# A change to a kernel

A Trainium2 kernel in Tile for eight cores. Each change is traced through the code before it is run; then its result is given, and at the end why.

## The inputs

From the reference program:

~~~python
kernel_name = 'mk_prb_d1_jaxref_r4_321df6'
_drawn_inputs = setup_float32
def setup_float32(seed: int=0):
    np.random.seed(seed)
    _w = jnp.asarray
    def _L0_attn_setup():
        import jax, jax.numpy as jnp
        import numpy as np
        NUM_HEADS = 16
        ROPE_BASE = 10000.0
        def _rotate_half(x):
            half = x.shape[-1] // 2
            x1, x2 = (x[..., :half], x[..., half:])
            return jnp.concatenate((-x2, x1), axis=-1)
        def _rope_cos_sin(seq_len, dim, dtype):
            inv_freq = 1.0 / ROPE_BASE ** (jnp.arange(0, dim, 2, dtype=jnp.float32) / dim)
            t = jnp.arange(seq_len, dtype=jnp.float32)
            freqs = jnp.einsum('i,j->ij', t, inv_freq)
            emb = jnp.concatenate((freqs, freqs), axis=-1)
            return (emb.astype(dtype), None)
        key = jax.random.key(0)
        k1, k2, k3 = jax.random.split(key, 3)
        B, S, D = (4, 256, 512)
        return {'hidden_states': jax.random.normal(k1, (B, S, D), dtype=jnp.float32), 'w_qkv': jax.random.normal(k2, (3 * D, D), dtype=jnp.float32) * 0.02, 'b_qkv': jax.random.normal(k3, (3 * D,), dtype=jnp.float32) * 0.02}
    _L0_attn_in = _L0_attn_setup()
    def _L0_ffn_setup():
        import jax, jax.numpy as jnp
        import numpy as np
        GROUP_SIZE = 64
        def ternary_quant(w_fp32, g=GROUP_SIZE):
            w = w_fp32.astype(jnp.bfloat16)
            w_g = w.reshape(-1, g)
            scale = jnp.clip(jnp.mean(jnp.abs(w_g), axis=-1, keepdims=True), 1e-08, None)
            q = jnp.clip(jnp.round(w_g / scale), -1, 1)
            w_hat = (q * scale).reshape(w.shape)
            return w + jax.lax.stop_gradient(w_hat - w)
        def rms_norm(x):
            eps = jnp.finfo(x.dtype).eps.astype(jnp.float32)
            xf = x.astype(jnp.float32)
            inv = jax.lax.rsqrt(jnp.mean(xf * xf, axis=-1, keepdims=True) + eps)
            return (xf * inv).astype(x.dtype)
        key = jax.random.key(0)
        k1, k2, k3 = jax.random.split(key, 3)
        B, S, D = (2, 512, 512)
        H = 4 * D
        x = jax.random.normal(k1, (B, S, D), dtype=jnp.float32).astype(jnp.bfloat16)
        w_gate_up = jax.random.normal(k2, (2 * H, D), dtype=jnp.float32) * 0.02
        w_proj = jax.random.normal(k3, (D, H), dtype=jnp.float32) * 0.02
        return {'x': x, 'w_gate_up': w_gate_up, 'w_proj': w_proj}
    _L0_ffn_in = _L0_ffn_setup()
    _d = {'L0_attn_hidden_states': _L0_attn_in['hidden_states'], 'L0_attn_w_qkv': _L0_attn_in['w_qkv'], 'L0_attn_b_qkv': _L0_attn_in['b_qkv'], 'L0_ffn_w_gate_up': _L0_ffn_in['w_gate_up'], 'L0_ffn_w_proj': _L0_ffn_in['w_proj']}
    _x0 = _d['L0_attn_hidden_states']
    _d['L0_attn_hidden_states'] = jax.random.normal(jax.random.fold_in(jax.random.key(0), 1), (1, 4096, 512), dtype=_x0.dtype)
    del _x0
    return _d
def setup_float32(seed=0):
    import zlib
    import numpy as np
    out = dict(_drawn_inputs(seed))
    spreads = {}
    factors = {'L0_attn_w_qkv': 2.983, 'L0_attn_b_qkv': 3.284}
    for name, (base, spread) in spreads.items():
        noise = np.random.default_rng([zlib.crc32(name.encode()), seed]).standard_normal(out[name].shape)
        drawn = base * np.exp(spread * noise) if base else spread * noise
        out[name] = jnp.asarray(drawn.astype(out[name].dtype))
    for name, factor in factors.items():
        out[name] = (out[name] * factor).astype(out[name].dtype)
    return out
def setup_inputs():
    return {k: jnp.asarray(v).astype(jnp.bfloat16) for k, v in setup_float32(0).items()}
~~~

## The kernel

This version passes the check below.

~~~python
import math
import numpy as np
import concourse.bass as bass
from concourse import mybir
F32 = mybir.dt.float32
BF = mybir.dt.bfloat16
I32 = mybir.dt.int32
ALU = mybir.AluOpType
ACT = mybir.ActivationFunctionType
AX = mybir.AxisListType
ENG = mybir.EngineType
GROUPS = [list(range(8))]
EIGHT = ("core_a", "core_b", "hbm")
S, D, HD = 4096, 512, 32
SCALE = 1.0 / math.sqrt(HD)
TOP = 86.0
PAIR_LIMIT = (TOP / SCALE) ** 2 * 0.97
VS = 2.0 ** -20
L_LOW, L_HIGH, L_FLOOR = VS * math.exp(-50.0), VS * math.exp(TOP - 0.5), 1e-32
MAGIC = 12582912.0
LN_EPS = 1e-5
RMS_EPS = float(np.finfo(np.float32).eps)
def input_shard_spec():
    return {
        "L0_attn_w_qkv": (EIGHT, None),
        "L0_attn_b_qkv": (EIGHT,),
        "L0_ffn_w_gate_up": (EIGHT, None),
        "L0_ffn_w_proj": (None, EIGHT),
    }
def rope_tables():
    inv = 1.0 / 10000.0 ** (np.arange(0, HD, 2, dtype=np.float32) / HD)
    ang = np.arange(S, dtype=np.float32)[None, :] * inv.astype(np.float32)[:, None]
    cos, sin = np.cos(ang), np.sin(ang)
    c = np.concatenate([cos, cos], 0)
    s = np.concatenate([-sin, sin], 0)
    return np.tile(c, (4, 1)).astype(np.float32), np.tile(s, (4, 1)).astype(np.float32)
def kernel(tc, ins, outs):
    import ml_dtypes
    nc = tc.nc
    x = ins["L0_attn_hidden_states"]
    wqkv, bqkv = ins["L0_attn_w_qkv"], ins["L0_attn_b_qkv"]
    wgu_in, wp_in = ins["L0_ffn_w_gate_up"], ins["L0_ffn_w_proj"]
    out = outs[0]
    cosn, sinn = rope_tables()
    cos_d = nc.inline_tensor(cosn.astype(ml_dtypes.bfloat16), name="rope_cos")
    sin_d = nc.inline_tensor(sinn.astype(ml_dtypes.bfloat16), name="rope_sin")
    id_d = nc.inline_tensor(np.eye(128).astype(ml_dtypes.bfloat16), name="ident")
    bones_d = nc.inline_tensor(np.kron(np.eye(4), np.ones((32, 1))).astype(ml_dtypes.bfloat16), name="bones")
    PSUM = bass.MemoryType.PSUM
    with (
        tc.tile_pool(name="const", bufs=1) as cp,
        tc.tile_pool(name="work", bufs=2) as wk,
        tc.tile_pool(name="pp", bufs=6) as ppool,
        tc.tile_pool(name="psS", bufs=3, space=PSUM) as psS,
        tc.tile_pool(name="psV", bufs=1, space=PSUM) as psV,
        tc.tile_pool(name="psF", bufs=1, space=PSUM) as psF,
        tc.tile_pool(name="scratch", bufs=1, space=bass.MemoryType.DRAM) as dp,
    ):
        xT = [cp.tile([128, 8, 4, 128], BF, name=f"xT{i}") for i in range(4)]
        orecv = [xT[s // 2][:, 4 * (s % 2):4 * (s % 2) + 4].rearrange("p r k t -> p (r k t)").rearrange("p (r f) -> p r f", r=8)
                 for s in range(8)]
        wgu = cp.tile([128, 4, 8, 4, 128], BF, name="wgu")
        wp = cp.tile([128, 8, 2, 512], BF, name="wp")
        frecv = [cp.tile([128, 8, 64], BF, name=f"frecv{i}") for i in range(4)]
        fsend = [cp.tile([128, 8, 64], BF, name=f"fsend{i}") for i in range(4)]
        QK = cp.tile([128, S], BF, name="QK")
        KQ = cp.tile([128, S], BF, name="KQ")
        V = cp.tile([128, 32, 2, 33], BF, name="V")
        hT = cp.tile([128, 16, 512], BF, name="hT")
        xn, gu_raw, gu_q, guT = (hT[:, 4 * a:4 * a + 4, :] for a in range(4))
        mine = cp.tile([128, 4, 4, 128], BF, name="mine")
        xt = cp.tile([128, 4, 512], BF, name="xt")
        attn = cp.tile([128, 8, 256], BF, name="attn")
        qk_d = dp.tile([128, S], BF, name="qk_d")
        wp_raw = cp.tile([128, 4, 256], BF, name="wp_raw")
        wp_q = cp.tile([128, 4, 256], BF, name="wp_q")
        wpT = cp.tile([128, 2, 512], BF, name="wpT")
        ident = cp.tile([128, 128], BF, name="ident")
        bones = cp.tile([128, 4], BF, name="bones")
        wq_raw = cp.tile([128, 512], BF, name="wq_raw")
        wv_raw = cp.tile([64, 512], BF, name="wv_raw")
        wA = cp.tile([128, 4, 128], BF, name="wA")
        wV = cp.tile([128, 4, 64], BF, name="wV")
        bqk = cp.tile([128, 1], BF, name="bqk")
        bcol = cp.tile([128, 1], F32, name="bcol")
        bv = cp.tile([1, 64], BF, name="bv")
        bvrow = cp.tile([1, 512], BF, name="bvrow")
        mhalf = cp.tile([128, 4], F32, name="mhalf")
        cmask = cp.tile([128, 2, 128], F32, name="cmask")
        onesrow = cp.tile([1, 128], BF, name="onesrow")
        ones32 = cp.tile([128, 128], F32, name="ones32")
        ssacc = cp.tile([128, 512], F32, name="ssacc")
        rr = cp.tile([128, 4], F32, name="rr")
        rstd = cp.tile([128, 4], F32, name="rstd")
        kp = cp.tile([128, 2], F32, name="kp")
        run = cp.tile([128, 1], F32, name="run")
        lall = cp.tile([128, 64], F32, name="lall")
        gfin = cp.tile([128, 1], F32, name="gfin")
        cnt = cp.tile([128, 1], I32, name="cnt")
        order = tc.manual_schedule(engines={ENG.PE, ENG.Activation, ENG.SP})
        order.__enter__()
        early = tc.manual_schedule(engines={ENG.DVE, ENG.Pool})
        early.__enter__()
        pid = nc.sync.partition_id()
        nc.gpsimd.memset(mhalf[:], -0.5)
        x4 = x[0].rearrange("(i t) c -> t i c", i=4)
        nc.sync.dma_start(out=xt[:, 0, :], in_=x4[bass.ds(pid * 128, 128), 0, :])
        nc.sync.dma_start(out=xt[:, 1:4, :], in_=x4[bass.ds(pid * 128, 128), 1:4, :])
        nc.scalar.dma_start(out=ident[:], in_=id_d[:, :])
        wsrc = wqkv[:, :].rearrange("(h t d) c -> t h d c", h=2, t=3)
        for t in range(2):
            nc.scalar.dma_start(out=wq_raw[64 * t:64 * t + 64, :], in_=wsrc[t])
        nc.scalar.dma_start(out=wv_raw[:], in_=wsrc[2])
        cs = [None] * 4
        def load_cs(i):
            cs[i] = wk.tile([128, 2, 1024], BF, name="cs")
            nc.sync.dma_start(out=cs[i][:, 0, :], in_=cos_d[:, 1024 * i:1024 * i + 1024])
            nc.sync.dma_start(out=cs[i][:, 1, :], in_=sin_d[:, 1024 * i:1024 * i + 1024])
        with nc.allow_non_contiguous_dma(reason="bias columns"):
            bsrc = bqkv[:].rearrange("(h t d) -> t h d", h=2, t=3)
            for t in range(2):
                nc.gpsimd.dma_start(out=bqk[64 * t:64 * t + 64, :], in_=bsrc[t].unsqueeze(2))
            nc.gpsimd.dma_start(out=bv[:].rearrange("p (h d) -> p h d", h=2), in_=bsrc[2].unsqueeze(0))
        load_cs(0)
        warm = cp.tile([1, 1], F32, name="warm")
        nc.vector.memset(warm[:], 0.0)
        nc.scalar.activation(warm[:], warm[:], ACT.Exp)
        nc.vector.memset(onesrow[:], 1.0)
        nc.vector.memset(ones32[:], 1.0)
        nc.vector.memset(kp[:], 0.0)
        nc.vector.memset(run[:], 0.0)
        nc.vector.memset(gfin[:], 1.0)
        coll = tc.collective(
            replica_groups=GROUPS, sems=21,
            shared_outs=[*(t[:] for t in xT), wgu[:], wp[:], *(t[:] for t in frecv)])
        with coll as cc:
            def gather(sem, dst, src, dst_tile):
                inc = cc.remote_dma_broadcast_einops(dst, src, remote_sem=cc.sems[sem], repeat="R p f -> S p R f")
                cc.wait_inc(cc.sems[sem], inc, acquire=[dst_tile])
            tq = psS.tile([128, 4, 128], BF, name="tq", tag="S")
            for kd in range(4):
                nc.tensor.transpose(tq[:, kd, :], wq_raw[:, 128 * kd:128 * kd + 128], ident[:])
            tv = psS.tile([128, 4, 64], BF, name="tv", tag="S")
            for kd in range(4):
                nc.tensor.transpose(tv[:, kd, :], wv_raw[:, 128 * kd:128 * kd + 128], ident[0:64, 0:64])
            nc.scalar.copy(wA[:], tq[:])
            nc.scalar.activation(wV[:], tv[:], ACT.Copy, scale=VS)
            mvs = []
            def ln_stats(i):
                st = wk.tile([128, 6], F32, name="st")
                mv = wk.tile([128, 2], F32, name="mv", bufs=4)
                nc.vector.bn_stats(st[:], xt[:, i, :])
                nc.vector.bn_aggr(mv[:], st[:])
                nc.vector.tensor_scalar(mv[:, 1:2], mv[:, 1:2], LN_EPS, None, op0=ALU.add)
                nc.gpsimd.tensor_tensor(rstd[:, i:i + 1], mv[:, 1:2], mhalf[:, 0:1], op=ALU.pow)
                mvs.append(mv)
            def ln_apply(i):
                nc.vector.tensor_scalar(xn[:, i, :], xt[:, i, :], mvs[i][:, 0:1], rstd[:, i:i + 1],
                                        op0=ALU.subtract, op1=ALU.mult)
                tp = psS.tile([128, 4, 128], BF, name="tp", tag="S")
                for kd in range(4):
                    nc.tensor.transpose(tp[:, kd, :], xn[:, i, 128 * kd:128 * kd + 128], ident[:])
                nc.scalar.copy(mine[:, i, :, :], tp[:])
            def send_x(i):
                gather(i, xT[i][:].rearrange("p r k t -> p r (k t)"), mine[:, i, :, :].rearrange("p k t -> p (k t)"), xT[i][:])
            quant = {}
            def quant_a(key, raw, qt, n):
                g = n // 64
                src = raw.rearrange("p (g e) -> p g e", e=64)
                sc = cp.tile([128, g], F32, name=f"sc{key}")
                scb = cp.tile([128, g], BF, name=f"scb{key}")
                inv = cp.tile([128, g], F32, name=f"inv{key}")
                nc.vector.tensor_reduce(sc[:], src, axis=AX.X, op=ALU.add, apply_absolute_value=True)
                nc.vector.tensor_scalar(scb[:], sc[:], 1.0 / 64, 1e-8, op0=ALU.mult, op1=ALU.max)
                nc.vector.reciprocal(inv[:], scb[:])
                q = qt.rearrange("p (g e) -> p g e", e=64)
                nc.gpsimd.tensor_tensor(q, src, inv[:].unsqueeze(2).to_broadcast([128, g, 64]), op=ALU.mult)
                quant[key] = (qt, q, scb, g)
            def quant_b(key):
                qt, q, scb, g = quant[key]
                nc.vector.tensor_scalar(qt, qt, MAGIC, MAGIC, op0=ALU.add, op1=ALU.subtract)
                nc.vector.tensor_scalar(qt, qt, 1.0, -1.0, op0=ALU.min, op1=ALU.max)
                nc.gpsimd.tensor_tensor(q, q, scb[:].unsqueeze(2).to_broadcast([128, g, 64]), op=ALU.mult)
            def gu_send(m):
                tw = psF.tile([128, 4, 128], BF, name="tw", tag="F")
                for kd in range(4):
                    nc.tensor.transpose(tw[:, kd, :], gu_q[:, m, 128 * kd:128 * kd + 128], ident[:])
                dst = guT[:, m, :].rearrange("p (k t) -> p k t", k=4)
                nc.vector.tensor_copy(dst, tw[:])
                gather(4 + m, wgu[:, m].rearrange("p r k t -> p r (k t)"), guT[:, m, :], wgu[:, m])
            def wp_send():
                for hb in range(2):
                    tw = psF.tile([128, 4, 128], BF, name="tw", tag="F")
                    for m in range(4):
                        nc.tensor.transpose(tw[:, m, :], wp_q[:, m, 128 * hb:128 * hb + 128], ident[:])
                    nc.vector.tensor_copy(wpT[:, hb, :], tw[:].rearrange("p m t -> p (m t)"))
                gather(8, wp[:].rearrange("p r k t -> p r (k t)"), wpT[:].rearrange("p k t -> p (k t)"), wp[:])
            raws, qbs, sqs, mxs, shs, t1s, qks = {}, {}, {}, {}, {}, {}, {}
            def qk_mm(j, pool, tag, on_act=False):
                i, r0 = j // 2, 4 * (j % 2)
                if j % 2 == 0:
                    qbs[i] = wk.tile([128, 1024], BF, name="qb")
                    sqs[i] = wk.tile([128, 1024], BF, name="sq")
                    shs[i] = wk.tile([128, 1024], BF, name="sh", bufs=1)
                    t1s[i] = wk.tile([128, 1024], BF, name="t1", bufs=1)
                    raws[i] = wk.tile([128, 1024], BF, name="raw")
                c = slice(512 * (j % 2), 512 * (j % 2) + 512)
                ps = pool.tile([128, 512], F32, name="ps", tag=tag)
                for kd in range(4):
                    nc.tensor.matmul(ps[:], wA[:, kd, :], xT[i][:, r0:r0 + 4, kd, :], start=kd == 0, stop=kd == 3)
                if on_act:
                    nc.scalar.activation(qbs[i][:, c], ps[:], ACT.Identity, bias=bcol[:, 0:1])
                    nc.scalar.activation(sqs[i][:, c], ps[:], ACT.Square, bias=bcol[:, 0:1])
                else:
                    nc.vector.tensor_scalar(qbs[i][:, c], ps[:], bcol[:, 0:1], None, op0=ALU.add)
            def square(i, c0, c1):
                nc.gpsimd.tensor_tensor(sqs[i][:, c0:c1], qbs[i][:, c0:c1], qbs[i][:, c0:c1], op=ALU.mult)
            def rope_cos(i, c0, c1, eng):
                eng.tensor_tensor(t1s[i][:, c0:c1], qbs[i][:, c0:c1], cs[i][:, 0, c0:c1], op=ALU.mult)
            def rope_sh(i, c0, c1):
                nc.vector.stream_shuffle(shs[i][:, c0:c1], qbs[i][:, c0:c1], [(a + 16) % 32 for a in range(32)])
            def rope_sin(i, c0, c1):
                nc.vector.tensor_tensor(shs[i][:, c0:c1], shs[i][:, c0:c1], cs[i][:, 1, c0:c1], op=ALU.mult)
            def rope_add(i, c0, c1):
                dst = QK[:, c0:c1] if (i, c0) == (0, 0) else raws[i][:, c0:c1]
                nc.vector.tensor_tensor(dst, t1s[i][:, c0:c1], shs[i][:, c0:c1], op=ALU.add)
                if c1 == 1024:
                    if i + 2 < 4:
                        load_cs(i + 2)
                    if i == 0:
                        nc.sync.dma_start(out=qk_d[:, 0:512], in_=QK[:, 0:512])
                        nc.sync.dma_start(out=qk_d[:, 512:1024], in_=raws[0][:, 512:1024])
                        nc.sync.dma_start(out=wp_raw[:], in_=wp_in[:, :].rearrange("(m p) c -> p m c", p=128))
                    else:
                        nc.sync.dma_start(out=qk_d[:, 1024 * i:1024 * i + 1024], in_=raws[i][:])
            def swap(sl, eng):
                if eng is nc.scalar:
                    nc.scalar.copy(KQ[0:64, sl], QK[64:128, sl])
                    nc.scalar.copy(KQ[64:128, sl], QK[0:64, sl])
                else:
                    eng.tensor_copy(KQ[0:64, sl], QK[64:128, sl])
                    eng.tensor_copy(KQ[64:128, sl], QK[0:64, sl])
            def v_chunk(i, pool, tag, on_act=False):
                ps = pool.tile([128, 8, 64], F32, name="ps", tag=tag)
                nc.tensor.matmul(ps[:].rearrange("p r f -> p (r f)"), onesrow[:], bvrow[:], start=True, stop=False, skip_group_check=True)
                for r in range(8):
                    for kd in range(4):
                        nc.tensor.matmul(ps[:, r, :], xT[i][:, r, kd, :], wV[:, kd, :], start=False, stop=kd == 3, skip_group_check=True)
                dst, src = V[:, 8 * i:8 * i + 8, :, 0:32], ps[:].rearrange("p r (h d) -> p r h d", h=2)
                if on_act:
                    nc.scalar.copy(dst, src)
                else:
                    nc.vector.tensor_copy(dst, src)
            gates = {}
            def norm1(j):
                i = j // 2
                ps = psF.tile([4, 512], F32, name="ps", tag="F")
                nc.tensor.matmul(ps[:], bones[:], sqs[i][:, 512 * (j % 2):512 * (j % 2) + 512], start=True, stop=True)
                if j % 2 == 0:
                    mxs[i] = wk.tile([4, 8], BF, name="mx")
                b0 = 4 * (j % 2)
                nc.vector.tensor_reduce(mxs[i][:, b0:b0 + 4], ps[:].rearrange("p (b t) -> p b t", b=4), axis=AX.X, op=ALU.max)
            def norm2(i):
                n = 8
                ps = psF.tile([128, 4, n], F32, name="ps", tag="F")
                row = wk.tile([128, 4, n], F32, name="row")
                pre = wk.tile([128, 2, n + 1], F32, name="pre")
                pr = wk.tile([128, 2, n], F32, name="pr")
                rm = wk.tile([128, 1], F32, name="rm")
                gt = cp.tile([128, 1], F32, name=f"gt{i}")
                gates[i] = gt
                for a in range(4):
                    nc.tensor.matmul(ps[:, a, :], ident[0:4, a:a + 1].to_broadcast([4, 128]), mxs[i][:], start=True, stop=True)
                nc.vector.tensor_copy(row[:], ps[:])
                nc.vector.tensor_copy(pre[:, :, 0], kp[:])
                for h in range(2):
                    k = row[:, 2 + h, :]
                    nc.vector.tensor_tensor_scan(pre[:, h, 1:n + 1], k, k, kp[:, h:h + 1], op0=ALU.max, op1=ALU.max)
                nc.vector.tensor_tensor(pr[:], row[:, 0:2, :], pre[:, :, 0:n], op=ALU.mult)
                nc.vector.tensor_copy(kp[:], pre[:, :, n])
                nc.vector.tensor_reduce(rm[:], pr[:].rearrange("p h b -> p (h b)"), axis=AX.X, op=ALU.max)
                nc.vector.tensor_tensor(run[:], run[:], rm[:], op=ALU.max)
                nc.vector.tensor_scalar(gt[:], run[:], PAIR_LIMIT, None, op0=ALU.is_le)
            def gate_qk(i, c0, c1, eng):
                sl = slice(1024 * i + c0, 1024 * i + c1)
                raw = raws[i][:, c0:c1]
                nc.vector.tensor_scalar(QK[:, sl], raw, gates[i][:], None, op0=ALU.mult)
                eng.tensor_copy(KQ[0:64, sl], QK[64:128, sl])
                eng.tensor_copy(KQ[64:128, sl], QK[0:64, sl])
            gates_m1 = {}
            def ffn_gate(k):
                m, r = k // 4, k % 4
                ps = psF.tile([128, 512], F32, name="ps", tag="F")
                for kd in range(4):
                    nc.tensor.matmul(ps[:], wgu[:, m, r, kd, :], mine[:, :, kd, :], start=kd == 0, stop=kd == 3)
                gc = wk.tile([128, 512], F32, name="gc")
                nc.vector.tensor_copy(gc[:], ps[:])
                gates_m1[k] = gc
            def ffn_act(k):
                gc = gates_m1[k]
                th = wk.tile([128, 512], F32, name="th")
                nc.scalar.activation(th[:], gc[:], ACT.Tanh, scale=0.5)
                m1 = th
                nc.vector.scalar_tensor_tensor(m1[:], th[:], 1.0, gc[:], op0=ALU.add, op1=ALU.mult)
                gates_m1[k] = m1
            def ffn_up(k):
                m, r = k // 4, k % 4
                hi = 4 * r + m
                ps = psF.tile([128, 512], F32, name="ps", tag="F")
                for kd in range(4):
                    nc.tensor.matmul(ps[:], wgu[:, m, 4 + r, kd, :], mine[:, :, kd, :], start=kd == 0, stop=kd == 3)
                nc.vector.scalar_tensor_tensor(hT[:, hi, :], gates_m1[k][:], 0.5, ps[:], op0=ALU.mult, op1=ALU.mult)
                if k == 0:
                    nc.gpsimd.tensor_tensor(ssacc[:], hT[:, hi, :], hT[:, hi, :], op=ALU.mult)
                else:
                    hsq = wk.tile([128, 512], F32, name="hsq")
                    nc.gpsimd.tensor_tensor(hsq[:], hT[:, hi, :], hT[:, hi, :], op=ALU.mult)
                    nc.gpsimd.tensor_tensor(ssacc[:], ssacc[:], hsq[:], op=ALU.add)
            def ffn_ss():
                ps = psS.tile([128, 4], F32, name="ss", tag="S")
                for tt in range(4):
                    nc.tensor.matmul(ps[:, tt:tt + 1], ssacc[:, 128 * tt:128 * tt + 128], ones32[:, 0:1], start=True, stop=True)
                ssm = wk.tile([128, 4], F32, name="ssm")
                nc.vector.tensor_scalar(ssm[:], ps[:], 1.0 / 2048, RMS_EPS, op0=ALU.mult, op1=ALU.add)
                nc.gpsimd.tensor_tensor(rr[:], ssm[:], mhalf[:], op=ALU.pow)
            proj_ps = {}
            def ffn_proj(tt, part):
                if part == 0:
                    proj_ps[tt] = psF.tile([128, 512], F32, name="ps", tag="F")
                ps = proj_ps[tt]
                for m in range(4 * part, 4 * part + 4):
                    nc.tensor.matmul(ps[:], hT[:, m, 128 * tt:128 * tt + 128], wp[:, m // 2, m % 2, :], start=m == 0, stop=m == 15)
                if part == 3:
                    nc.vector.scalar_tensor_tensor(fsend[tt][:], ps[:].rearrange("p (s f) -> p s f", s=8), rr[:, tt:tt + 1],
                                                   xt[:, tt, :].rearrange("p (s f) -> p s f", s=8), op0=ALU.mult, op1=ALU.add)
                    inc = cc.remote_dma_broadcast_einops(frecv[tt][:], fsend[tt][:], remote_sem=cc.sems[9 + tt], rearrange="R p S f -> S p R f")
                    cc.wait_inc(cc.sems[9 + tt], inc, acquire=[frecv[tt][:]])
            units = []
            for s in range(8):
                units += [(s, "A", 4 * s), (s, "B", 4 * s + 1), (s, "C", 4 * s + 2)]
                units += [(s, "full", kb) for kb in range(4 * s)]
            n_units = len(units)
            last = {u[0]: n for n, u in enumerate(units)}
            probs = {}
            def segs(u):
                s, kind, kb = u
                if kind in ("full", "A"):
                    return [(kb, 0, 0)]
                if kind == "B":
                    return [(kb, 1, 0), (kb + 2, 3, 384)]
                return [(kb, 2, 0)]
            def scores(ns, after_first=None):
                tiles = {}
                for n in ns:
                    u = units[n]
                    s = u[0]
                    g = 64 * (n % 2)
                    kt, qt = (KQ, QK) if g == 0 else (QK, KQ)
                    ps = psS.tile([128, 2, 512], F32, name="sc", tag="S")
                    tiles[n] = ps
                    for h in range(2):
                        p0 = g + 32 * h
                        for kb, qb, col in segs(u):
                            w = 128 * (4 - qb)
                            nc.tensor.matmul(ps[:, h, col:col + w], kt[p0:p0 + 32, 128 * kb:128 * kb + 128],
                                             qt[p0:p0 + 32, 512 * s + 128 * qb:512 * s + 512],
                                             start=True, stop=True, tile_position=(p0, 0))
                for n in ns:
                    u = units[n]
                    ps = tiles[n]
                    if u[1] != "full":
                        with tc.high_priority(offset=80):
                            for kb, qb, col in segs(u):
                                blk = ps[:, :, col:col + 128]
                                nc.vector.scalar_tensor_tensor(blk, blk, TOP / SCALE, cmask[:], op0=ALU.min, op1=ALU.add)
                                w = 128 * (4 - qb)
                                if s == 0 and w > 128:
                                    rest = ps[:, :, col + 128:col + w]
                                    nc.vector.tensor_scalar(rest, rest, TOP / SCALE, None, op0=ALU.min)
                    P = ppool.tile([128, 2, 512], BF, name="P")
                    w = 256 if u[1] == "C" else 512
                    nc.scalar.activation(P[:, :, 0:w], ps[:, :, 0:w], ACT.Exp, scale=SCALE)
                    probs[n] = P
                    if after_first is not None:
                        after_first()
                        after_first = None
            acc = {}
            def pv(n):
                u = units[n]
                s = u[0]
                P = probs.pop(n)
                first = s not in acc
                if first:
                    acc[s] = psV.tile([128, 4, 2, 33], F32, name="acc")
                a = acc[s]
                done = n == last[s]
                for kb, qb0, col in segs(u):
                    for h in range(2):
                        for qb in range(qb0, 4):
                            c = col + 128 * (qb - qb0)
                            nc.tensor.matmul(a[:, qb, h, :], P[:, h, c:c + 128], V[:, kb, h, :],
                                             start=first, stop=(done and h == 1 and qb == 3), skip_group_check=True)
                            first = False
                if s == 7 and u[1] == "C":
                    nc.vector.tensor_copy(lall[:, 56:64].rearrange("p (q h) -> p q h", q=4), a[:, :, :, 32])
                if done:
                    av = wk.tile([128, 4, 2, 33], F32, name="av")
                    with tc.high_priority(offset=120):
                        nc.vector.tensor_copy(av[:], a[:])
                    l = av[:, :, :, 32]
                    if s < 7:
                        nc.vector.tensor_copy(lall[:, 8 * s:8 * s + 8].rearrange("p (q h) -> p q h", q=4), l)
                    rl = wk.tile([128, 4, 2, 1], F32, name="rl")
                    nc.vector.tensor_scalar(rl[:, :, :, 0], l, L_FLOOR, None, op0=ALU.max)
                    nc.vector.reciprocal(rl[:], rl[:])
                    if s == 7:
                        nc.vector.tensor_scalar(rl[:], rl[:], gfin[:], None, op0=ALU.mult)
                    nc.vector.tensor_tensor(attn[:, s, :].rearrange("p (q h d) -> p q h d", q=4, h=2), av[:, :, :, 0:32],
                                            rl[:].to_broadcast([128, 4, 2, 32]), op=ALU.mult)
            def flag():
                lm = wk.tile([128, 2], F32, name="lm")
                nc.vector.tensor_reduce(lm[:, 0:1], lall[:], axis=AX.X, op=ALU.min)
                nc.vector.tensor_reduce(lm[:, 1:2], lall[:], axis=AX.X, op=ALU.max)
                nc.vector.tensor_scalar(lm[:, 0:1], lm[:, 0:1], L_LOW, None, op0=ALU.is_lt)
                nc.vector.tensor_scalar(lm[:, 1:2], lm[:, 1:2], L_HIGH, None, op0=ALU.is_gt)
                nv = wk.tile([1, 1], F32, name="nv")
                nc.vector.tensor_scalar(nv[:], run[0:1, :], PAIR_LIMIT, None, op0=ALU.is_gt)
                ps = psF.tile([128, 1], F32, name="ps", tag="F")
                nc.tensor.matmul(ps[:], ones32[:], lm[:, 0:1], start=True, stop=False)
                nc.tensor.matmul(ps[:], ones32[:], lm[:, 1:2], start=False, stop=False)
                nc.tensor.matmul(ps[:], ones32[0:1, :], nv[:], start=False, stop=True)
                nc.vector.tensor_copy(cnt[:], ps[:])
                nc.vector.tensor_scalar(gfin[:], ps[:], 0.5, None, op0=ALU.is_lt)
            def safe_path():
                qa = hT[0:32].rearrange("p (h a) b -> p h (a b)", h=2)
                ka = wp[0:32].rearrange("p (h a) k b -> p h (a k b)", h=2)
                flat = wgu[:].rearrange("p m r k t -> p (m r k t)")
                sc = flat[:, 0:8192].bitcast(F32)
                P = flat[:, 8192:12288]
                PT = flat[:, 12288:16384].rearrange("p (k t) -> p k t", k=32)
                for h in range(2):
                    nc.sync.dma_start(out=qa[:, h, :], in_=qk_d[32 * h:32 * h + 32, :])
                    nc.sync.dma_start(out=ka[:, h, :], in_=qk_d[64 + 32 * h:96 + 32 * h, :])
                kidx = mine[:].rearrange("p i k t -> p (i k t)").bitcast(F32)
                mk = xt[:].rearrange("p i c -> p (i c)").bitcast(F32)
                qidx = wk.tile([128, 4], F32, name="qidx", bufs=1)
                nc.gpsimd.iota(kidx, pattern=[[1, 1024]], base=0, channel_multiplier=0, allow_small_or_imprecise_dtypes=True)
                nc.gpsimd.iota(qidx[:], pattern=[[-1024, 4]], base=0, channel_multiplier=1, allow_small_or_imprecise_dtypes=True)
                av_ = attn[:].rearrange("p s f -> p (s f)")
                with tc.For_i(0, 32, 1) as qb:
                    for h in range(2):
                        p0 = 32 * h
                        for c in range(4):
                            ps = psS.tile([128, 2, 512], F32, name="sc", tag="S")
                            for e in range(2):
                                k0 = 1024 * c + 512 * e
                                nc.tensor.matmul(ps[:, e, :], qa[:, h, bass.ds(qb * 128, 128)], ka[:, h, k0:k0 + 512], start=True, stop=True)
                            nc.vector.tensor_scalar(mk, kidx, qidx[:, c:c + 1], -1e30, op0=ALU.is_gt, op1=ALU.mult)
                            nc.vector.scalar_tensor_tensor(sc[:, 1024 * c:1024 * c + 1024], ps[:].rearrange("p e f -> p (e f)"), SCALE,
                                                           mk, op0=ALU.mult, op1=ALU.add)
                        mxr = wk.tile([128, 1], F32, name="mxr")
                        nc.vector.tensor_reduce(mxr[:], sc, axis=AX.X, op=ALU.max)
                        nc.vector.tensor_scalar(mxr[:], mxr[:], -1.0, None, op0=ALU.mult)
                        nc.scalar.activation(P, sc, ACT.Exp, bias=mxr[:])
                        for c in range(4):
                            tp = psS.tile([128, 8, 128], BF, name="tp", tag="S")
                            for e in range(8):
                                nc.tensor.transpose(tp[:, e, :], P[:, 1024 * c + 128 * e:1024 * c + 128 * e + 128], ident[:])
                            nc.vector.tensor_copy(PT[:, 8 * c:8 * c + 8, :], tp[:])
                        o = psF.tile([128, 33], F32, name="o", tag="F")
                        for k in range(32):
                            nc.tensor.matmul(o[:], PT[:, k, :], V[:, k, h, :], start=k == 0, stop=k == 31)
                        rl = wk.tile([128, 1], F32, name="rlf")
                        nc.vector.reciprocal(rl[:], o[:, 32:33])
                        nc.vector.tensor_scalar(av_[:, bass.ds(qb * 64 + p0, 32)], o[:, 0:32], rl[:], None, op0=ALU.mult)
                    nc.vector.tensor_scalar(qidx[:], qidx[:], 128.0, None, op0=ALU.add)
                nc.vector.tensor_tensor(frecv[3][:, 4:8, :], frecv[3][:, 4:8, :], attn[:, 7, :].rearrange("p (q f) -> p q f", q=4), op=ALU.add)
            def finish(s):
                i, r0 = s // 2, 4 * (s % 2)
                fin = wk.tile([128, 256], BF, name="fin", bufs=5)
                nc.vector.tensor_tensor(fin[:].rearrange("p (q f) -> p q f", q=4), attn[:, s, :].rearrange("p (q f) -> p q f", q=4),
                                        frecv[i][:, r0:r0 + 4, :], op=ALU.add)
                gather(12 + 1 + s, orecv[s], fin[:], orecv[s])
            def store(s):
                with nc.allow_non_contiguous_dma(reason="128-byte runs"):
                    for qb in range(4):
                        r = 512 * s + 128 * qb
                        nc.sync.dma_start(out=out[0, r:r + 128, :].rearrange("p (r f) -> p r f", r=8),
                                          in_=orecv[s][:, :, 64 * qb:64 * qb + 64])
            scratch = psS.tile([128, 512], F32, name="scratch", tag="S")
            def qa_(m):
                quant_a(f"g{m}", gu_raw[:, m, :], gu_q[:, m, :], 512)
            touch = dp.tile([2, 8], BF, name="touch")
            ln_stats(0)
            nc.gpsimd.memset(V[:, :, :, 32:33], VS)
            nc.gpsimd.memset(cmask[:], 0.0)
            nc.gpsimd.affine_select(out=cmask[:], in_=cmask[:], pattern=[[0, 2], [1, 128]], compare_op=ALU.is_ge,
                                    fill=-1.0e5, base=0, channel_multiplier=-1)
            ln_apply(0)
            ln_stats(1)
            send_x(0)
            nc.sync.dma_start(out=touch[0:1, :], in_=mine[0:1, 0, 0, 0:8])
            nc.sync.dma_start(out=bones[:], in_=bones_d[:, :])
            load_cs(1)
            ln_stats(2)
            ln_apply(1)
            send_x(1)
            ln_stats(3)
            ln_apply(2)
            nc.vector.tensor_copy(bcol[:], bqk[:])
            nc.vector.tensor_scalar(bvrow[:].rearrange("p (r f) -> p r f", r=8), bv[:].unsqueeze(1).to_broadcast([1, 8, 64]), VS, None, op0=ALU.mult)
            ln_apply(3)
            send_x(2)
            for _ in range(4):
                nc.tensor.matmul(scratch[:], ident[:], mine[:, 0, :, :], start=True, stop=True)
            send_x(3)
            qk_mm(0, psS, "S", True)
            qk_mm(1, psS, "S", True)
            rope_cos(0, 0, 512, nc.vector)
            rope_sh(0, 0, 512)
            rope_sin(0, 0, 512)
            rope_add(0, 0, 512)
            nc.sync.dma_start(out=touch[1:2, :], in_=QK[0:1, 0:8])
            nc.sync.dma_start(out=gu_raw, in_=wgu_in[:, :].rearrange("(m p) c -> p m c", p=128))
            swap(slice(0, 512), nc.vector)
            rope_cos(0, 512, 1024, nc.vector)
            v_chunk(0, psS, "S", True)
            scores([0, 1])
            rope_sh(0, 512, 1024)
            rope_sin(0, 512, 1024)
            rope_add(0, 512, 1024)
            early.__exit__(None, None, None)
            norm1(0)
            norm1(1)
            qa_(0)
            quant_b("g0")
            norm2(0)
            scores([2])
            gate_qk(0, 512, 1024, nc.vector)
            qk_mm(2, psF, "F", True)
            pv(0)
            pv(1)
            rope_sh(1, 0, 512)
            rope_cos(1, 0, 512, nc.vector)
            qk_mm(3, psF, "F", True)
            rope_sin(1, 0, 512)
            rope_add(1, 0, 512)
            norm1(2)
            rope_sh(1, 512, 1024)
            rope_cos(1, 512, 1024, nc.vector)
            qa_(1)
            def step1():
                norm1(3)
                rope_sin(1, 512, 1024)
                rope_add(1, 512, 1024)
                quant_b("g1")
                qa_(2)
            def step2():
                norm2(1)
                gate_qk(1, 0, 1024, nc.vector)
            def step3():
                quant_b("g2")
                qa_(3)
            def step4():
                quant_b("g3")
            main = {}
            aux = {}
            seq = []
            def qk_pair(i, part):
                if part == 0:
                    qk_mm(2 * i, psF, "F")
                    square(i, 0, 512)
                else:
                    qk_mm(2 * i + 1, psF, "F")
                    square(i, 512, 1024)
                    rope_sh(i, 0, 1024)
                    rope_cos(i, 0, 1024, nc.vector)
            def gate_pair(i):
                gate_qk(i, 0, 1024, nc.gpsimd)
            aux[1] = [step1]
            aux[2] = [step2]
            aux[3] = [step3]
            aux[4] = [step4]
            f = lambda a, b: [f"f{k}" for k in range(a, b)]
            plan = (["v1", "v2", "v3", "q4", "q5"] + f(0, 6) + ["q6", "q7"] + f(6, 10) + [""] + f(10, 16)
                    + ["p0", "p1", "p2", "p3"])
            for tok in plan:
                if not tok:
                    seq.append(("", 0, lambda: None))
                elif tok[0] == "p":
                    if tok == "p0":
                        aux.setdefault(len(seq) + 3, []).append(ffn_ss)
                    for part in range(4):
                        seq.append(("p", 0, lambda tt=int(tok[1]), part=part: ffn_proj(tt, part)))
                elif tok[0] == "q":
                    j = int(tok[1])
                    seq.append(("qk", j, lambda j=j: qk_pair(j // 2, j % 2)))
                elif tok[0] == "v":
                    seq.append(("v", int(tok[1]), lambda i=int(tok[1]): v_chunk(i, psF, "F")))
                else:
                    k = int(tok[1:])
                    seq.append(("gate", k, lambda k=k: ffn_gate(k)))
                    seq.append(("up", k, lambda k=k: ffn_up(k)))
            first_b = 1
            for a, (kind, j, f) in enumerate(seq):
                b = first_b + a
                main[b] = (kind, j, f)
                if kind == "qk" and j % 2:
                    i = j // 2
                    aux.setdefault(b + 1, []).append(lambda i=i: rope_sin(i, 0, 1024))
                    aux.setdefault(b + 1, []).append(lambda j=j: norm1(j - 1))
                    aux.setdefault(b + 2, []).append(lambda i=i: rope_add(i, 0, 1024))
                    aux.setdefault(b + 2, []).append(lambda j=j: norm1(j))
                    aux.setdefault(b + 3, []).append(lambda i=i: norm2(i))
                    aux.setdefault(b + 4, []).append(lambda i=i: gate_pair(i))
            aux.setdefault(2, []).append(lambda: gu_send(0))
            aux.setdefault(5, []).append(lambda: gu_send(1))
            aux.setdefault(7, []).append(lambda: gu_send(2))
            aux.setdefault(8, []).append(lambda: gu_send(3))
            aux.setdefault(14, []).append(wp_send)
            aux.setdefault(5, []).append(lambda: quant_a("p", wp_raw[:].rearrange("p m c -> p (m c)"), wp_q[:].rearrange("p m c -> p (m c)"), 1024))
            aux.setdefault(8, []).append(lambda: quant_b("p"))
            end_main = first_b + len(seq)
            pairs = [[2 * a + 1, 2 * a + 2] for a in range(1, (n_units + 1) // 2)]
            pairs = [[n for n in p if n < n_units] for p in pairs]
            queue = [2]
            checked = False
            sent = 0
            stored = 0
            pend_act = None
            flag_b = None
            for b, ns in enumerate(pairs, start=1):
                if pend_act is not None:
                    scores(ns, lambda k=pend_act: ffn_act(k))
                    pend_act = None
                else:
                    scores(ns)
                for f in aux.get(b, []):
                    f()
                for n in queue:
                    pv(n)
                    if units[n][0] == 7 and units[n][1] == "C":
                        flag_b = max(b + 1, end_main)
                queue = ns
                if b in main:
                    kind, j, f = main[b]
                    f()
                    if kind == "gate":
                        pend_act = j
                if flag_b == b:
                    flag()
                if not checked and flag_b is not None and b > flag_b and b >= end_main:
                    checked = True
                    cv = nc.values_load(cnt[0:1, 0:1], min_val=0, max_val=1000)
                    with tc.If(cv > 0):
                        safe_path()
                if checked and sent < 7:
                    finish(sent)
                    sent += 1
                    if sent - stored > 1:
                        store(stored)
                        stored += 1
            for n in queue:
                pv(n)
            while sent < 8:
                finish(sent)
                sent += 1
            while stored < 8:
                store(stored)
                stored += 1
            order.__exit__(None, None, None)
~~~

## The check

Each version is built for the chip and then run in the instruction-level simulator with its race detector on. The run must end, and the outputs must be finite and agree with the reference within bounds. A version can fail by a data race, a semaphore race, a deadlock, NaN or inf, wrong values, a read of memory that it has not written, or a refusal by the build. The simulator fills memory that was never written with NaN and refuses most reads of bytes that still belong to an earlier tile. Tile gives a tile its slot at its first write; tiles of one tag take their slots in the order in which the code first writes them, while other ready work may be reordered; a deadlock over slots is found when the kernel is built.

## Change 1, to the kernel above

~~~diff
--- before.py
+++ after.py
@@ -186,15 +186,17 @@
                 for kd in range(4):
                     nc.tensor.transpose(tw[:, kd, :], gu_q[:, m, 128 * kd:128 * kd + 128], ident[:])
                 dst = guT[:, m, :].rearrange("p (k t) -> p k t", k=4)
-                nc.vector.tensor_copy(dst, tw[:])
+                with tc.high_priority(offset=100):
+                    nc.vector.tensor_copy(dst, tw[:])
                 gather(4 + m, wgu[:, m].rearrange("p r k t -> p r (k t)"), guT[:, m, :], wgu[:, m])
-            def wp_send():
-                for hb in range(2):
-                    tw = psF.tile([128, 4, 128], BF, name="tw", tag="F")
-                    for m in range(4):
-                        nc.tensor.transpose(tw[:, m, :], wp_q[:, m, 128 * hb:128 * hb + 128], ident[:])
+            def wp_send(hb):
+                tw = psF.tile([128, 4, 128], BF, name="tw", tag="F")
+                for m in range(4):
+                    nc.tensor.transpose(tw[:, m, :], wp_q[:, m, 128 * hb:128 * hb + 128], ident[:])
+                with tc.high_priority(offset=100):
                     nc.vector.tensor_copy(wpT[:, hb, :], tw[:].rearrange("p m t -> p (m t)"))
-                gather(8, wp[:].rearrange("p r k t -> p r (k t)"), wpT[:].rearrange("p k t -> p (k t)"), wp[:])
+                if hb:
+                    gather(8, wp[:].rearrange("p r k t -> p r (k t)"), wpT[:].rearrange("p k t -> p (k t)"), wp[:])
             raws, qbs, sqs, mxs, shs, t1s, qks = {}, {}, {}, {}, {}, {}, {}
             def qk_mm(j, pool, tag, on_act=False):
                 i, r0 = j // 2, 4 * (j % 2)
@@ -212,7 +214,8 @@
                     nc.scalar.activation(qbs[i][:, c], ps[:], ACT.Identity, bias=bcol[:, 0:1])
                     nc.scalar.activation(sqs[i][:, c], ps[:], ACT.Square, bias=bcol[:, 0:1])
                 else:
-                    nc.vector.tensor_scalar(qbs[i][:, c], ps[:], bcol[:, 0:1], None, op0=ALU.add)
+                    with tc.high_priority(offset=100):
+                        nc.vector.tensor_scalar(qbs[i][:, c], ps[:], bcol[:, 0:1], None, op0=ALU.add)
             def square(i, c0, c1):
                 nc.gpsimd.tensor_tensor(sqs[i][:, c0:c1], qbs[i][:, c0:c1], qbs[i][:, c0:c1], op=ALU.mult)
             def rope_cos(i, c0, c1, eng):
@@ -259,7 +262,8 @@
                 if j % 2 == 0:
                     mxs[i] = wk.tile([4, 8], BF, name="mx")
                 b0 = 4 * (j % 2)
-                nc.vector.tensor_reduce(mxs[i][:, b0:b0 + 4], ps[:].rearrange("p (b t) -> p b t", b=4), axis=AX.X, op=ALU.max)
+                with tc.high_priority(offset=100):
+                    nc.vector.tensor_reduce(mxs[i][:, b0:b0 + 4], ps[:].rearrange("p (b t) -> p b t", b=4), axis=AX.X, op=ALU.max)
             def norm2(i):
                 n = 8
                 ps = psF.tile([128, 4, n], F32, name="ps", tag="F")
@@ -271,7 +275,8 @@
                 gates[i] = gt
                 for a in range(4):
                     nc.tensor.matmul(ps[:, a, :], ident[0:4, a:a + 1].to_broadcast([4, 128]), mxs[i][:], start=True, stop=True)
-                nc.vector.tensor_copy(row[:], ps[:])
+                with tc.high_priority(offset=100):
+                    nc.vector.tensor_copy(row[:], ps[:])
                 nc.vector.tensor_copy(pre[:, :, 0], kp[:])
                 for h in range(2):
                     k = row[:, 2 + h, :]
@@ -294,7 +299,8 @@
                 for kd in range(4):
                     nc.tensor.matmul(ps[:], wgu[:, m, r, kd, :], mine[:, :, kd, :], start=kd == 0, stop=kd == 3)
                 gc = wk.tile([128, 512], F32, name="gc")
-                nc.vector.tensor_copy(gc[:], ps[:])
+                with tc.high_priority(offset=100):
+                    nc.vector.tensor_copy(gc[:], ps[:])
                 gates_m1[k] = gc
             def ffn_act(k):
                 gc = gates_m1[k]
@@ -309,7 +315,8 @@
                 ps = psF.tile([128, 512], F32, name="ps", tag="F")
                 for kd in range(4):
                     nc.tensor.matmul(ps[:], wgu[:, m, 4 + r, kd, :], mine[:, :, kd, :], start=kd == 0, stop=kd == 3)
-                nc.vector.scalar_tensor_tensor(hT[:, hi, :], gates_m1[k][:], 0.5, ps[:], op0=ALU.mult, op1=ALU.mult)
+                with tc.high_priority(offset=100):
+                    nc.vector.scalar_tensor_tensor(hT[:, hi, :], gates_m1[k][:], 0.5, ps[:], op0=ALU.mult, op1=ALU.mult)
                 if k == 0:
                     nc.gpsimd.tensor_tensor(ssacc[:], hT[:, hi, :], hT[:, hi, :], op=ALU.mult)
                 else:
@@ -425,7 +432,7 @@
                 nc.vector.tensor_scalar(lm[:, 1:2], lm[:, 1:2], L_HIGH, None, op0=ALU.is_gt)
                 nv = wk.tile([1, 1], F32, name="nv")
                 nc.vector.tensor_scalar(nv[:], run[0:1, :], PAIR_LIMIT, None, op0=ALU.is_gt)
-                ps = psF.tile([128, 1], F32, name="ps", tag="F")
+                ps = psS.tile([128, 1], F32, name="fl", tag="S")
                 nc.tensor.matmul(ps[:], ones32[:], lm[:, 0:1], start=True, stop=False)
                 nc.tensor.matmul(ps[:], ones32[:], lm[:, 1:2], start=False, stop=False)
                 nc.tensor.matmul(ps[:], ones32[0:1, :], nv[:], start=False, stop=True)
@@ -482,11 +489,10 @@
                                         frecv[i][:, r0:r0 + 4, :], op=ALU.add)
                 gather(12 + 1 + s, orecv[s], fin[:], orecv[s])
             def store(s):
-                with nc.allow_non_contiguous_dma(reason="128-byte runs"):
-                    for qb in range(4):
-                        r = 512 * s + 128 * qb
-                        nc.sync.dma_start(out=out[0, r:r + 128, :].rearrange("p (r f) -> p r f", r=8),
-                                          in_=orecv[s][:, :, 64 * qb:64 * qb + 64])
+                ot = hT[:, 4 * (s % 4):4 * (s % 4) + 4, :]
+                nc.vector.tensor_copy(ot.rearrange("p q (r f) -> p q r f", r=8), orecv[s].rearrange("p r (q f) -> p q r f", q=4))
+                nc.sync.dma_start(out=out[0, 512 * s:512 * s + 512, :].rearrange("(q p) c -> p q c", q=4),
+                                  in_=ot)
             scratch = psS.tile([128, 512], F32, name="scratch", tag="S")
             def qa_(m):
                 quant_a(f"g{m}", gu_raw[:, m, :], gu_q[:, m, :], 512)
@@ -617,7 +623,8 @@
             aux.setdefault(5, []).append(lambda: gu_send(1))
             aux.setdefault(7, []).append(lambda: gu_send(2))
             aux.setdefault(8, []).append(lambda: gu_send(3))
-            aux.setdefault(14, []).append(wp_send)
+            aux.setdefault(13, []).append(lambda: wp_send(0))
+            aux.setdefault(15, []).append(lambda: wp_send(1))
             aux.setdefault(5, []).append(lambda: quant_a("p", wp_raw[:].rearrange("p m c -> p (m c)"), wp_q[:].rearrange("p m c -> p (m c)"), 1024))
             aux.setdefault(8, []).append(lambda: quant_b("p"))
             end_main = first_b + len(seq)
@@ -640,7 +647,7 @@
                 for n in queue:
                     pv(n)
                     if units[n][0] == 7 and units[n][1] == "C":
-                        flag_b = max(b + 1, end_main)
+                        flag_b = b + 1
                 queue = ns
                 if b in main:
                     kind, j, f = main[b]
~~~

### Trace

1. Hunks in order.
 - `gu_send`: the DVE evacuation of `tw` (psF, tag F) gets priority 100.
 - `wp_send(hb)`: one half per call, one F tile each. The gather on sems[8] comes only when `hb` is 1.
 - `qk_mm` (non-ACT branch), `norm1`, `norm2`, `ffn_gate`, `ffn_up`: DVE reads of an F tile get priority 100. They write `qb`, `mx`, `row`, `gc` and `hT`.
 - `flag`: the PSUM tile moves from psF/F to psS/S, named `fl`.
 - `store(s)`: a DVE copy from `orecv[s]` to `hT[:, 4*(s%4):…]`, then one SP DMA instead of four.
 - aux: `wp_send(0)` at b=13 and `wp_send(1)` at b=15, replacing b=14.
 - `flag_b = b + 1` without the `end_main` floor.

2. Schedule numbers. `units` holds 8·3 + 4·28 = 136 entries. Strip 7 begins at n=105, so its "C" is n=107. `pairs` runs b=1..67, with pair b holding 2b+1 and 2b+2, so 107 is in pair 53 and its `pv` runs at b=54. `seq` has 3+2+12+2+8+1+12+16 = 56 entries, so main covers b=1..56 and `end_main` is 57. Projection units fill b=41..56. `flag_b` becomes 55 where it was 57. The check needs `b > flag_b and b >= end_main`, so it moves from b=58 to b=57.

3. Does `flag()` at b=55 collide with the open projection? Tile `proj_ps[3]` is first written at b=53 and read at b=56, holding the only F slot throughout. A psF tile in `flag` would wait on that slot while PE, in manual order, could not reach part 3. The new line `ps = psS.tile([128, 1], F32, name="fl", tag="S")` avoids that slot. At b=55 the PE order is scores(55), pv of pair 54, projection part 2, then the flag matmuls. An S slot comes free when an earlier Exp finishes. Those Exps write `P` from six buffers, of which about four are live. The flag matmuls need `lm` from DVE, which needs `lall`, which needs only earlier PE work. The tile is released by the `cnt` and `gfin` DVE reads, which wait on nothing later. No cycle forms.

4. Bank budget: S is 3 × 4 KiB (six banks), `acc` one, F one, eight in all. `fl` is smaller than `sc`, so the tag does not grow. Its first matmul has start=True, which the Trainium skill says clears the bits of its bank over the written quadrants; only `fl` lives in that bank then.

5. Are the flag's inputs complete at b=55? `lall[:, 0:56]` is filled by the `done` blocks of strips 0..6, the last at n=104. `lall[:, 56:64]` is copied from `a[:, :, :, 32]` in the `units == "C"` branch at b=54. `run` ends with `norm2(3)`: q7 is at b=19, so b=22. None of these changes between b=55 and b=57, so `cnt` and `gfin` have the same values. `gfin` is read only when strip 7 finishes, after b=67.

6. Is the `If` at b=57 too early? `safe_path` reuses `hT`, `wp`, `wgu`, `xt`, `mine` and `frecv[3]`. The last `ffn_proj(3, 3)`, which reads `hT`, `wp`, `xt` and sends `fsend[3]`, is traced at b=56. The acquire of `frecv[3]` is in the same call. So every normal user precedes the block in code, and each core has issued its own send before it waits for its peers'. Psum F is free once that result is read. This closes on the kept condition `b >= end_main`.

7. `wp_send` halves. Do both halves exist before the gather? hb=0 writes `wpT[:, 0, :]` at b=13; hb=1 writes `wpT[:, 1, :]` and then gathers at b=15. Both copies are ordinary tracked writes to `wpT`. `wp_q` is quantised by `quant_a` at b=5 and `quant_b` at b=8. For slots: gates are at b=6, 8, …, 14 and ups at b=7, 9, …, 15; aux runs before main. At b=13 the gate-3 tile from b=12 is released by its `gc` copy, then `tw` is used, then up 3. At b=15 gate 4 is likewise released. F is never open across an iteration there. First use of `wp` is at b=41. The increment on sems[8] happens once, as before.

8. Can raised priority cause a slot deadlock? Take `gc`, two buffers. Its write for k=2 needs gate 2's matmuls, and PE order puts those after up 1, whose F tile is released only by the `hT` multiply that reads `gates_m1[1]`. Hence m1 of k=0 and k=1 are done and the slot is free when that copy is ready. The k=15 trip has the same shape.
 For `qb`: i=2 needs qb[0]'s readers, i=3 needs qb[1]'s ropes and square. These are DVE/Pool/ACT instructions far earlier in the code, at b=1 against b=18, and none needs the later tile. `mx` and `row` are two-buffered with predecessors consumed two norms earlier.
 Priority alters only which ready work goes first; data dependencies stay. All raised sites run after `early.__exit__`, since earlier `qk_mm` calls pass `on_act=True`.

9. Store shapes. `ot` is [128,4,512], viewed as [128,4,8,64]. `orecv[s]` is [128,8,256], viewed as "p q r f", again [128,4,8,64]. So ot[p,q,64r+f] = orecv[p,r,64q+f]. The DMA puts ot[p,q,c] at row 512s+128q+p. The old form put orecv[p,r,64q+f] at row 512s+128q+p, column 64r+f: identical. All BF16, so the SP DMA casts nothing, and three free dimensions on one SBUF input are legal for this `tensor_copy` on VectorE.

10. Are `hT` and `orecv` safe for this? The first `store(0)` is traced at b=58 when sent=2. `hT` readers (projection by b=56, the Pool squares, `qa` in `safe_path`) precede it in code and are tracked. store(4) reuses rows 0..3 and must wait for store(0)'s DMA read, a tracked WAR on the same tile. `hT` is not in `shared_outs`, so no peer writes it. `orecv[s]` is read after `gather(12 + 1 + s, …)` with `acquire=[dst_tile]`; DVE reads `frecv` under the same kind of acquire in `finish`.

11. Could DVE waiting on remote data stop the cores? Each core sends finish(s) before its own store(s) copy can be ready, since the acquire follows its send. All cores have one program, so the lowest unmet s always has every sender able to proceed. For a peer's `xT` being overwritten: finish(s) needs `frecv` from all peers, sent after their projections, which follow their last `xT` read at b=19 in PE order. The move to b=57 leaves this intact.

12. Weighing. No fault is found. The riskiest new access is the staging copy into `hT` beside its earlier readers; it closes on `ffn_proj` and the `If` being traced before `store(0)` and on tracked dependencies. Next is the earlier flag, closed by the psS tile and by `b >= end_main`. What remains is builder behaviour under the new priorities. The forecast is a pass.

Verdict before the run: it passes the check (chance of passing: 88 in 100).

### Result

The version passed the check.

## Why change 1 passed

A near version deadlocked:

~~~text
concourse.bass_interp.DeadlockException: Deadlock detected!
Tile ps_2670 (needed by I-2671, InstMatmult from kernel.py::436) is waiting for a slot of tag 'F' of pool 'psF' (bufs=1); all of that tag's slots are held by ps_2601.
If the tiles on a line above must be live at the same time, raise bufs= for their tag or give some of them another tag.
Core 0, ins I-2672, InstMatmult from kernel.py::437 deadlocked waiting for instruction I-2671, InstMatmult from kernel.py::436 to start in instruction I-2672
Core 0, ins I-2673, InstMatmult from kernel.py::438 deadlocked waiting for instruction I-2672, InstMatmult from kernel.py::437 to start in instruction I-2673
[cut]
~~~

From that version to this one:

~~~diff
--- before.py
+++ after.py
@@ -433,5 +433,5 @@
                 nv = wk.tile([1, 1], F32, name="nv")
                 nc.vector.tensor_scalar(nv[:], run[0:1, :], PAIR_LIMIT, None, op0=ALU.is_gt)
-                ps = psF.tile([128, 1], F32, name="ps", tag="F")
+                ps = psS.tile([128, 1], F32, name="fl", tag="S")
                 nc.tensor.matmul(ps[:], ones32[:], lm[:, 0:1], start=True, stop=False)
                 nc.tensor.matmul(ps[:], ones32[:], lm[:, 1:2], start=False, stop=False)
~~~

The tightest place is `flag()` at b=55. The change sets `flag_b = b + 1`, and unit 107 (strip 7, "C") goes through `pv` at b=54. `ffn_proj(3, part)` runs at b=53 to 56 on one `psF` tile, tag F, `bufs=1`. Tile's rule, from the language and the message, is that a tile waits for a slot of its tag. An F tile in `flag` would wait for the projection tile. That tile is freed only after part 3 at b=56, and PE, in manual order, has the flag matmuls first.

The near version is exactly that. Its message says `ps_2670`, needed by I-2671, waits for tag 'F' of `psF`, all held by `ps_2601`; I-2672 and I-2673 queue behind it. The message does not say which F tile `ps_2601` is, but the only one open at b=55 is `proj_ps[3]`. The only differing line, `ps = psS.tile([128, 1], F32, name="fl", tag="S")`, takes one of three S slots, each freed by an Exp of earlier scores.

In the earlier passing kernel the F tile was harmless because `max(b + 1, end_main)` put `flag` at b=57, after part 3. The safe path still starts no sooner than b=57 through `b >= end_main`. The near version gave no program, so its hang never reaches a chip.

The trace in hindsight. The forecast was right. Step 3 decided it: it placed the flag at b=55 inside the open projection and named the psS line. Step 2's b numbers, 136 units, 56 entries and `end_main` 57 recount correctly.

Step 8 is false in "qb[1]'s ropes and square" and "DVE/Pool/ACT instructions": `square` is called only from `qk_pair`, for i=2 and 3, so `qb[1]` is read by `rope_sh` and `rope_cos`, all DVE and all before the loop, so "at b=1" is wrong too. The conclusion stands.

Step 6 is too wide in "every normal user precedes the block in code": `finish(6)` and `finish(7)` read `frecv[3]` after the `If`, and the new `store` writes `hT` after it. Both are tracked accesses that follow the block, so its conclusion stands as well.

Step 8's claim that priority only picks among ready work rests on builder behaviour; the pass shows only that the raised priorities caused no deadlock in this build. The staging through `hT` and the split `wp_send` passed too.

To carry over. When a change moves a block earlier in a manually ordered engine queue, list the tiles of each one-slot tag still open at the new place, and check that the block's tiles do not need such a slot before its release is issued.
